# A change to a kernel

A Trainium2 kernel in raw Bass. Each change is traced through the code before it is run; then its result is given, and at the end why.

## The inputs

From the reference program:

~~~python
kernel_name = 'mk_gnn_preln_d4_gnn_r32_3f9e62'
~~~

The reference program's inputs, by name, type and shape:

~~~text
x: float32 [3125, 64]
src: int32 [53125]
dst: int32 [53125]
edge_attr_32: float32 [53125, 32]
edge_attr_64: float32 [53125, 64]
edge_weight: float32 [53125]
edge_weight_n2: float32 [53125]
L0_gnn_u: float32 [16, 1]
L0_gnn_W1: float32 [97, 128]
L0_gnn_b1: float32 [128]
L0_gnn_W2: float32 [128, 64]
L0_gnn_b2: float32 [64]
L1_gnn_W: float32 [64, 512]
L1_gnn_att_src: float32 [8, 64]
L1_gnn_att_dst: float32 [8, 64]
L1_gnn_bias: float32 [64]
L2_gnn_W1_msg: float32 [192, 64]
L2_gnn_b1_msg: float32 [64]
L2_gnn_W2_msg: float32 [64, 64]
L2_gnn_b2_msg: float32 [64]
L2_gnn_W1_upd: float32 [128, 64]
L2_gnn_b1_upd: float32 [64]
L2_gnn_W2_upd: float32 [64, 64]
L2_gnn_b2_upd: float32 [64]
L3_gnn_W: float32 [64, 64]
L3_gnn_b: float32 [64]
L3_gnn_deg_coeff: float32 [2]
L3_gnn_coeff_param: float32 [3]
L3_gnn_scale_param: float32 [1]
~~~

## The kernel

This version passes the check below. Parts that the changes do not touch are left out, as marked.

~~~python
import concourse.bass as bass
from concourse import mybir
# ... lines 3 to 8 stand in the diff
AX = mybir.AxisListType
P = 128
N = 3125
E = 53125
NT = 25
NP = NT * P
M = N + E
J = 440
L = P * J
SORT_W = 512
SORT_L = P * SORT_W
CP = L // SORT_W
TB = 44
NBLK = J // TB
RING = 2
BIG = 3.4028235e38
KEY_ONE = 1 << 28
D = 64
H = 8
WIN = 16
NWIN = 196
ACC_W = 200
IB = 12
BODIES = 54
ITEMS = IB * BODIES
IBW = 16
# ... lines 35 to 40 stand in the diff
FLAT = TB + 1
SETTLE = 10
EARLY = TB // 2
LEFT = 6
ROUNDS = NBLK // RING
# ... lines 46 to 50 left out
LAST = ((0, 24), (24, 12), (36, 8))
# ... lines 52 to 54 left out
PAIRS = [(2 * i, min(2, NT - 2 * i)) for i in range((NT + 1) // 2)]
def pairs_of(group):
    w, n = group
    return (n + 1) // 2, D * min(n, 2)
def pair_cols(t, w, n, k):
    return t[:, w + 2 * k:w + min(2 * k + 2, n), :].rearrange("p w d -> p (w d)")
# ... lines 61 to 66 stand in the diff
    def __init__(self, name, sb, dram):
        self.name = name
        self.keep = sb("keep" + name, [P, J])
        self.after = sb("after" + name, [P, J])
# ... lines 71 to 76 left out
        self.key = dram("key" + name, (SORT_L,), I32)
# ... lines 78 to 80 left out
def build(nc, a, out):
    top = ExitStack()
    with top:
        K = Kern()
        K.nc, K.a, K.out = nc, a, out
        K.semaphores, K.gathers = [], []
        def sb(n, s, d=F32):
            return top.enter_context(nc.sbuf_tensor(n, s, d))
        def dram(n, s, d=F32):
            return nc.dram_tensor(n, s, d, kind="Internal").ap()
        K.ident = sb("ident", [P, P])
        K.x = sb("x", [P, NT, D])
        K.hn = sb("hn", [P, NT, D])
        K.by_src = Order("s", sb, dram)
        K.by_dst = Order("d", sb, dram)
        K.meta = sb("meta", [P, J, 2], I32)
        K.st = sb("st", [P, D])
        K.nodes = sb("nodes", [P, J])
        K.keepc = sb("keepc", [CP, SORT_W])
        K.nxc = sb("nxc", [CP, 1])
        K.nmc = sb("nmc", [CP, 2])
        K.node0c = sb("node0c", [CP, 1], I32)
        K.nodec = sb("nodec", [CP, SORT_W])
        K.base = sb("base", [P, J])
        K.co = sb("co", [P, 5])
        K.co_parts = sb("co_parts", [P, 8])
        K.item_out = sb("item_out", [1, BODIES, IBW], I32)
        K.body_w = sb("body_w", [1, BODIES], I32)
        K.item_slot = sb("item_slot", [1, BODIES, IBW], I32)
        K.item_first = sb("item_first", [1, BODIES], I32)
        K.srct = sb("srct", [P, J], I32)
        K.cid = sb("cid", [P, SORT_W], I32)
        K.pcol = sb("pcol", [P, 1], I32)
        K.iot = sb("iot", [P, NP])
        K.sums0 = dram("sums0", (L, D))
        K.sums2 = dram("sums2", (L, D))
        K.sums3 = dram("sums3", (L, D))
        K.rowsd = dram("rowsd", (P, J, RE), I32)
        K.recp = dram("recp", (L, RE), I32)
        K.pairs = dram("pairs", (SORT_L,), I32)
        K.share = dram("share", (NP,))
        K.tab1 = dram("tab1", (NP, R1))
        K.tab2 = dram("tab2", (2 * NP, R2))
# ... lines 124 to 129 stand in the diff
                K.first = FirstList(first)
                sort_sources(K)
                layer0_pass(K)
            layer0_finish(K)
            with nc.sbuf_tensor("F", [P, H, SORT_W], F32) as K.F, \
                    nc.sbuf_tensor("item_rel", [P, ITEMS], F32) as K.item_rel, \
                    nc.sbuf_tensor("sel", [P, 4, ITEMS], F32) as K.sel:
                with nc.sbuf_tensor("atp", [P, J, 2 * H], F32) as K.atp, Phase(K, "l1g") as rows:
                    K.l1 = SourceRows(rows)
# ... lines 139 to 141 left out
                with nc.sbuf_tensor("acc", [P, ACC_W, D + 1], F32) as K.acc, Phase(K, "l1t") as tail:
# ... lines 143 to 147 left out
            with nc.sbuf_tensor("wh", [P, NT, R3], F32) as K.wh:
                with Phase(K, "l2o") as ph:
# ... lines 150 to 152 left out
                with Phase(K, "l3o") as ph:
                    T = Layer3Tail(ph)
                    layer3_gather(K, T)
# ... lines 156 to 162 stand in the diff
        if after != n + 1:
            sp.sem_clear(range(first, n + 1))
# ... lines 165 to 171 stand in the diff
    def __enter__(self):
        return self
    def __exit__(self, kind, *rest):
        if kind is None and self.meet:
# ... lines 176 to 192 left out
class Phase:
    def __init__(self, K, name):
        self.K, self.nc, self.name, self.st = K, K.nc, name, ExitStack()
# ... lines 196 to 200 left out
    def sb(self, n, s, d=F32):
        return self.st.enter_context(self.nc.sbuf_tensor(f"{self.name}_{n}", s, d))
    def ps(self, n, s=(P, 512), d=F32):
        return self.st.enter_context(self.nc.psum_tensor(f"{self.name}_{n}", list(s), d))
    def sem(self, n):
        s = self.nc.alloc_semaphore(name=f"{self.name}_{n}")
        self.K.semaphores.append(s)
        return s
    def gather_sem(self, n):
        return self.K.gathers.pop(0) if self.K.gathers else (self.sem(n), 0)
    def sems(self, *names):
        return [self.sem(n) for n in names]
class FirstList:
    def __init__(self, ph):
# ... lines 215 to 217 left out
        self.ranked, self.loaded, ph.K.by_src.indexed = ph.sems("ranked", "loaded", "indexed")
def sort_sources(K):
    nc = K.nc
    W = SORT_W
    with Phase(K, "sorts") as ph:
        raw = ph.sb("raw", [P, W], I32)
        X = [ph.sb("x0", [P, W]), ph.sb("x1", [P, W])]
# ... lines 225 to 230 left out
        loaded, step, turned, copied, done_, stored = ph.sems("loaded", "step", "turned", "copied", "done", "stored")
# ... lines 232 to 237 left out
        with Step(nc, pool_ahead=True) as block:
            @block.gpsimd
            def _(pool):
# ... lines 241 to 246 left out
                nc.gpsimd.affine_select(out=K.ident[:, :], in_=K.ident[:, :], compare_op=ALU.not_equal, fill=1.0,
                                        base=0, pattern=[[-1, P]], channel_multiplier=1).then_inc(framed, 1)
# ... lines 249 to 269 left out
            def _(pe):
                for i in range(AHEAD):
                    edges.project(nc, pe, i)
                pe.wait_ge(framed, 1)
                for m in range(len(turns)):
                    turn_blocks(nc, pe, turns[m], banks, K.ident[:, :], step, turned)
                    for i in units_after(m):
                        edges.project(nc, pe, i)
# ... lines 278 to 334 left out
def sort_network(v, dve, X, banks, side, sgn, flip, neg, step, copied, turns):
# ... lines 336 to 338 left out
    ready = None
# ... lines 340 to 388 left out
    m, c, ready, d = turn
# ... lines 390 to 396 left out
    m, c, ready, d = turn
# ... lines 398 to 401 left out
def sort_destinations(K):
    nc = K.nc
    W = SORT_W
    with Phase(K, "sortd") as ph:
        raw = ph.sb("raw", [P, W], I32)
        node = ph.sb("node", [P, 2, W], I32)
        other = ph.sb("other", [P, 2, W], I32)
        X = [ph.sb("x0", [P, 2 * W]), ph.sb("x1", [P, 2 * W])]
# ... lines 410 to 415 left out
        loaded, step, turned, copied, done_, stored = ph.sems("loaded", "step", "turned", "copied", "done", "stored")
        turns = []
        with Step(nc, pool_ahead=True) as block:
# ... lines 419 to 434 left out
            def _(pe):
                for m in range(len(turns)):
                    turn_blocks(nc, pe, turns[m], banks, K.ident[:, :], step, turned)
            @block.scalar
            def _(act):
                for m in range(len(turns)):
                    keep_partners(nc, act, turns[m], banks, side, turned, copied)
            @block.sync
            def _(sp):
                sp.dma_start(raw[:, :], K.a["nodesd"].rearrange("(p f) -> p f", p=P)).then_inc(loaded, 16)
                sp.dma_start(other[:, 0, :], K.a["srcs"].rearrange("(p f) -> p f", p=P)).then_inc(loaded, 16)
                sp.dma_start(other[:, 1, :], K.a["edge_bits"].rearrange("(p f) -> p f", p=P)).then_inc(loaded, 16)
                sp.wait_ge(done_, 1)
                sp.dma_start(K.pairs.rearrange("(p f) -> p f", p=P), node[:, 0, :]).then_inc(stored, 16)
                sp.dma_start(K.by_dst.key.rearrange("(p f) -> p f", p=P), node[:, 1, :]).then_inc(stored, 16)
                sp.wait_ge(stored, 32)
# ... lines 451 to 458 left out
        self.stored = [ph.sem(f"edges_stored{s}") for s in range(STAGES)]
        self.blank, self.laid, self.listed, self.projected, self.kept, self.done = ph.sems(
            "edge_blank", "laid", "listed", "projected", "kept", "edges_done")
# ... lines 462 to 476 left out
        for (first, _), landed in zip(LOADS, self.fetched):
# ... lines 478 to 514 left out
def list_setup(K, by):
    nc = K.nc
    with Phase(K, "set" + by.name) as ph:
# ... lines 518 to 527 left out
        node = ph.sb("node", [P, J])
# ... lines 529 to 531 left out
        turned = ph.sb("turned", [P, J + 1])
# ... lines 533 to 542 left out
        rows = [ph.ps(f"rows{i}", (P, 3 * 512)).rearrange("p (w j) -> p w j", j=512) for i in range(2)]
        after_p = ph.ps("after_p")
        keyed, loaded, hot, fetched, counted, begun, shifted, stored, blank = ph.sems(
# ... lines 546 to 551 left out
        keep, after, node0, fk, nm = by.keep, by.after, by.node0, by.fk, by.nm
        with Step(nc, pool_ahead=True) as block:
# ... lines 554 to 566 left out
            def _(dve):
# ... lines 568 to 635 left out
                for w, n in groups:
# ... lines 637 to 639 left out
                    v.scalar_tensor_tensor(held[:, ws], K.iot[:, ws], f[:, 0:1], past[:, ws], ALU.is_gt, ALU.subtract).then_inc(hot, 1)
# ... lines 641 to 658 left out
            def _(pe):
                for t, (w, n) in enumerate(groups):
                    pe.wait_ge(hot, t + 1)
                    if t >= 2:
                        pe.wait_ge(counted, t - 1)
                    for i in range(n):
                        last = nc.tensor.matmul(rows[t % 2][:, i, 0:J + 1], held[:, (w + i) * P:(w + i + 1) * P], turned[:, :],
                                                start=True, stop=True)
                    last.then_inc(fetched, 1)
# ... lines 668 to 670 left out
def rounds(engine, body, n=None):
    body(0, True)
    with engine.Fori(1, n or NBLK // RING) as it:
        body(it, False)
class Ring:
    def __init__(self, ph, width, dt=F32, size=RING, rows=True):
        self.size = size
        self.rows = ph.sb("rows", [P, size, TB, width], dt) if rows else None
        gathered = [ph.gather_sem(f"gathered{s}") for s in range(size)]
        self.gathered = [sem for sem, base in gathered]
        self.base = [base for sem, base in gathered]
# ... lines 682 to 693 stand in the diff
            nc.gpsimd.indirect_dma_start(
                out=ring.rows[:, s, j, :], out_offset=None, in_=table,
                in_offset=bass.IndirectOffsetOnAxis(ap=index(b, s, j), axis=axis)
            ).then_inc(landed, 16)
def pieces(ring, last):
    whole = [(b, 0, TB, ring.gathered[b % RING], ring.base[b % RING] + (b // RING + 1) * TB * 16) for b in range(NBLK - 1)]
    return whole + [(NBLK - 1, c, n, sem, base + n * 16) for (c, n), (sem, base) in zip(LAST, last)]
def seg_masks(v, keep, js, kb, mb=None, nb=None, mk=None):
    v.tensor_copy(kb[:, :], keep[:, js])
# ... lines 703 to 712 left out
def layer0_pass(K):
    nc = K.nc
    half = D // 2
    with Phase(K, "l0g") as ph:
        rows = ph.sb("rows", [P, J, R0], I32)
        K.bound = ph.sb("bound", [P, J])
        gathered = [ph.sem(f"gathered{b}") for b in range(NBLK)]
        K.gathers, K.recent = [(k, TB * 16) for k in gathered], list(gathered)
        begun = ph.sem("begun")
        list_setup(K, K.by_src)
        with Step(nc, pool_ahead=True) as block:
            @block.gpsimd
            def _(pool):
                pool.wait_ge(K.edges.done, 1)
                pool.wait_ge(K.by_src.indexed, 1)
                pool.sem_inc(begun, 1)
                for j in range(J):
                    nc.gpsimd.indirect_dma_start(
                        out=rows[:, j, :], out_offset=None, in_=K.a["rec_s"],
                        in_offset=bass.IndirectOffsetOnAxis(ap=K.by_src.ent[:, j:j + 1], axis=0)
                    ).then_inc(gathered[j // TB], 16)
# ... lines 734 to 744 left out
def layer0_sums(K, rows, gathered):
    nc = K.nc
    half = D // 2
    with Phase(K, "l0s") as ph:
# ... lines 749 to 752 left out
        sums = ph.sb("sums", [P, TB, D])
        blank, filled, scanned, packed = ph.sems("blank", "filled", "scanned", "packed")
        stored = ph.sem("stored")
        out = K.sums0.rearrange("(p j) d -> p j d", p=P)
        with Step(nc, pool_ahead=True) as block:
            @block.sync
            def _(sp):
                for b in range(NBLK):
                    sp.wait_ge(packed, b + 1)
                    sp.dma_start(out[:, b * TB:(b + 1) * TB, :], sums[:, :, :]).then_inc(stored, 16)
                K.edges.wait_stored(sp)
                sp.wait_ge(stored, NBLK * 16)
            @block.scalar
            def _(act):
                def fill(b):
                    s, js = b % RING, slice(b * TB, (b + 1) * TB)
# ... lines 769 to 815 left out
def collect(K, by, table, nsum, res, pool_ahead=False):
    nc = K.nc
    with Phase(K, "col" + table.tensor.name) as ph:
# ... lines 819 to 830 left out
        ready, begun, made, pm, got = ph.sems("ready", "begun", "made", "pm", "got")
        K.recent = K.recent + [got]
        nm, fk, end = by.nm, by.fk, by.end
        with Step(nc, pool_ahead) as block:
            @block.gpsimd
            def _(pool):
                pool.wait_ge(ready, 1)
                pool.sem_inc(begun, 1)
                for w in range(NT):
                    nc.gpsimd.indirect_dma_start(out=res[:, w, :], out_offset=None, in_=table,
                                                 in_offset=bass.IndirectOffsetOnAxis(ap=end[:, w:w + 1], axis=0)).then_inc(got, 16)
            @block.tensor
            def _(pe):
# ... lines 844 to 849 left out
                for w in range(NT):
                    last = nc.tensor.matmul(bp[w // 7][:, w % 7 * (D + 1):(w % 7 + 1) * (D + 1)], sel[:, w * P:(w + 1) * P], car[:, :],
# ... lines 852 to 901 left out
def node_dense(K, name, feat, F, w1, hid, func, b1, w2, put, w1d=None, pool_ahead=False, send=None, after=None):
# ... lines 903 to 905 left out
    with Phase(K, name) as ph:
# ... lines 907 to 912 left out
        turned, moved, second, used = ph.sems("turned", "moved", "second", "used")
        two = w2 is not None
        if two:
            first, acted = ph.sems("first", "acted")
        if two or w1 is not None:
            loaded = ph.sem("loaded")
        nl = (w1 is not None) + 2 * two
        C = D if two else hid
# ... lines 921 to 990 left out
            def _(dve):
                for t, (w, n) in enumerate(groups):
                    dve.wait_ge(second, t + 1)
                    put(nc.vector, slice(w, w + n), pc[t % 2][:, 0:n * C].rearrange("p (w c) -> p w c", c=C)).then_inc(used, 1)
                    if after is not None:
                        nc.vector.drain()
                        after(nc.vector, slice(w, w + n), n)
class Normalise:
    def __init__(self, K, ph):
        self.K = K
# ... lines 1001 to 1033 left out
            def _(act):
                act.wait_ge(self.spread, 1)
                nc.scalar.sqrt(var[:, :], var[:, :]).then_inc(self.rooted, 1)
def layer0_finish(K):
# ... lines 1038 to 1044 left out
        loaded = ph.sem("loaded")
# ... lines 1046 to 1051 left out
            def _(sp):
                sp.dma_start(b2[:, :], K.a["L0_gnn_b2"].unsqueeze(0).to_broadcast([P, D])).then_inc(loaded, 16)
                sp.dma_start(u0[:, :], K.a["L0_gnn_u"][0:1, :].to_broadcast([P, 1])).then_inc(loaded, 16)
# ... lines 1055 to 1080 left out
    with Phase(K, "t1") as ph:
        W = ph.sb("W", [D, H, D])
# ... lines 1083 to 1085 left out
        tab = ph.sb("tab", [P, NT, R1])
        loaded = ph.sem("loaded")
        with Step(nc, True) as block:
            @block.sync
            def _(sp):
                sp.dma_start(W[:, :, :], K.a["L1_gnn_W"].rearrange("k (h c) -> k h c", h=H)).then_inc(loaded, 16)
                for i, n in enumerate(("L1_gnn_att_src", "L1_gnn_att_dst")):
                    sp.dma_start(at[:, i], K.a[n].unsqueeze(0).to_broadcast([D, H, D])).then_inc(loaded, 16)
# ... lines 1094 to 1114 left out
            def _(sp):
                sp.wait_ge(past, 1)
                renew_semaphores(K, sp)
                sp.wait_ge(tabled, 16 * NG)
                sp.sem_inc(renewed, 1)
class EdgeRows:
    def __init__(self, ph):
        had = len(ph.K.semaphores)
        self.ring = Ring(ph, RE, I32)
        self.ordered = ph.sem("ordered")
        self.stored = [ph.sem(f"stored{s}") for s in range(RING)]
        self.past, self.tabled, self.renewed = ph.sems("past", "tabled", "renewed")
        self.sems = ph.K.semaphores[had:]
def store_edges(K, nc, pool, cols, s, count):
    pool.wait_ge(K.rows.ring.gathered[s], count)
    nc.gpsimd.dma_start(K.rowsd[:, cols, :], K.rows.ring.rows[:, s]).then_inc(K.rows.stored[s], 16)
def early_edges(K, first, n):
    nc = K.nc
    ring = K.rows.ring
    with Step(nc, meet=False) as block:
        @block.gpsimd
        def _(pool):
            if first == RING * TB:
                pool.wait_ge(K.rows.ordered, 1)
                K.edges.wait_stored(pool)
                pool.sem_inc(ring.begun, 1)
            else:
                pool.sem_inc(K.rows.past, 1)
            for c in range(first, first + n):
# ... lines 1144 to 1147 left out
                ).then_inc(ring.gathered[s], 16)
def remaining_edges(K):
    nc = K.nc
    ring, stored = K.rows.ring, K.rows.stored
    with Step(nc, meet=False) as block:
        @block.gpsimd
        def _(pool):
            def gather(b, it, s, between):
                pool.wait_ge(stored[s], (it - 1) * 16)
                pool.sem_inc(ring.begun, 1)
                for j in range(TB):
# ... lines 1159 to 1163 left out
                    ).then_inc(ring.gathered[s], 16)
            def store(it, s):
                store_edges(K, nc, pool, slice((it * RING + s) * TB, (it * RING + s + 1) * TB), s, it * TB * 16)
            for c in range(2 * RING * TB - LEFT, 2 * RING * TB):
                nc.gpsimd.indirect_dma_start(
                    out=ring.rows[:, 1, c % TB, :], out_offset=None, in_=K.recp,
                    in_offset=bass.IndirectOffsetOnAxis(ap=K.by_dst.ent[:, c:c + 1], axis=0)
                ).then_inc(ring.gathered[1], 16)
            for it in range(2, ROUNDS):
                gather(it * RING, it, 0, (it - 1, 1))
                gather(it * RING + 1, it, 1, (it, 0))
            gather(0, ROUNDS, 0, (ROUNDS - 1, 1))
            gather(1, ROUNDS, 1, None)
def src_to_tiles(K):
    nc = K.nc
    with Phase(K, "s2t") as ph:
        keyc = ph.sb("keyc", [CP, SORT_W], I32)
# ... lines 1181 to 1196 stand in the diff
                dve.wait_ge(loaded, 32)
                v.tensor_scalar(nodei[:, :], keyc[:, :], 13, None, ALU.logical_shift_right)
                v.tensor_scalar(srci[:, :], keyc[:, :], 0xFFF, None, ALU.bitwise_and)
                v.tensor_scalar(nxt[:, :], nxt[:, :], 12, 1, ALU.logical_shift_right, ALU.bitwise_and)
                v.drain()
                v.tensor_scalar(keyc[:, :], keyc[:, :], 12, 1, ALU.logical_shift_right, ALU.bitwise_and)
# ... lines 1203 to 1208 stand in the diff
                v.tensor_copy(K.node0c[:, :], nodei[:, 0:1])
                v.drain()
                v.tensor_tensor(K.nmc[:, 0:1], K.keepc[:, 0:1], same[:, :], ALU.mult)
                v.tensor_tensor(K.nmc[:, 1:2], K.nxc[:, :], same[:, :], ALU.mult)
                dve.wait_ge(turned, 1)
                v.tensor_copy(K.srct[:, :].rearrange("q (p g) -> q g p", g=4),
                              turn[:, :].rearrange("q (g p) -> q g p", g=4)[:, :, 0:CP])
            @block.tensor
            def _(pe):
                pe.wait_ge(ready, 1)
                for g in range(4):
                    last = nc.tensor.transpose(turn[:, g * P:g * P + CP], srcf[:, g * P:(g + 1) * P], K.ident[0:CP, 0:CP])
                last.then_inc(turned, 1)
class SourceRows:
    def __init__(self, ph):
# ... lines 1224 to 1232 stand in the diff
            pool.wait_ge(K.rows.renewed, 1)
            def ready(b, s, it):
                if it:
# ... lines 1236 to 1251 stand in the diff
        key = ph.sb("key", [P, J], I32)
        loaded = ph.sem("loaded")
        with Step(nc, True) as block:
            @block.sync
            def _(sp):
                sp.dma_start(key[:, :], K.by_dst.key[0:L].rearrange("(p j) -> p j", p=P)).then_inc(loaded, 16)
            @block.vector
            def _(dve):
                dve.wait_ge(loaded, 16)
                nc.vector.tensor_scalar(K.by_dst.ent[:, :], key[:, :], 0xFFFF, None, ALU.bitwise_and)
                nc.vector.drain().then_inc(K.rows.ordered, 1)
def layer1_softmax(K):
    nc = K.nc
    W = SORT_W
    with Phase(K, "l1s") as ph:
        A = ph.sb("A", [CP, 2 * H, W])
        F = K.F[0:CP]
        first = ph.sb("first", [P, R1])
# ... lines 1270 to 1274 left out
        last = ph.sb("last", [CP, H])
# ... lines 1276 to 1280 left out
        turned, taken, got, made, crossed, ready, expd, begin, begun = ph.sems(
            "turned", "taken", "got", "made", "crossed", "ready", "expd", "begin", "begun")
        with Step(nc, True) as block:
            @block.gpsimd
            def _(pool):
                pool.wait_ge(begin, 1)
                pool.sem_inc(begun, 1)
                nc.gpsimd.indirect_dma_start(out=first[0:CP, :], out_offset=None, in_=K.tab1,
                                             in_offset=bass.IndirectOffsetOnAxis(ap=K.node0c[:, 0:1], axis=0)).then_inc(got, 16)
            @block.tensor
            def _(pe):
                for s in range(RING):
                    pe.wait_ge(K.l1.kept[s], NBLK // RING)
                for r in range(2 * H):
# ... lines 1295 to 1298 left out
                    lt.then_inc(turned, 1)
                pe.wait_ge(made, 1)
                for i in range(2):
                    nc.tensor.matmul(small[0:H, i * P:i * P + CP], nmb[:, i, :], K.ident[0:CP, 0:CP], start=True, stop=True)
                nc.tensor.transpose(small[0:H, 2 * P:2 * P + CP], last[:, :], K.ident[0:CP, 0:CP]).then_inc(crossed, 1)
                pe.wait_ge(made, 2)
# ... lines 1305 to 1310 left out
            def _(act):
                for h in range(H):
                    act.wait_ge(ready, h + 1)
                    nc.scalar.activation(F[:, h, :], F[:, h, :], ACT.Exp).then_inc(expd, 1)
                for s in range(RING):
                    act.wait_ge(K.l1.stored[s], NBLK // RING * 16)
# ... lines 1317 to 1386 left out
def layer1_items(K):
    nc = K.nc
    HI = ITEMS // 2
    with Phase(K, "l1i") as ph:
# ... lines 1391 to 1398 left out
        first = ph.sb("first", [1, BODIES])
        slot = ph.sb("slot", [1, ITEMS])
        place = ph.sb("place", [1, ITEMS])
# ... lines 1402 to 1405 left out
        far, loaded, compared, counted, selected, spread = ph.sems(
            "far", "loaded", "compared", "counted", "selected", "spread")
        with Step(nc, act_ahead=True) as block:
            @block.sync
            def _(sp):
                st = K.by_dst.startd.rearrange("(w s) -> w s", s=WIN)
                sp.wait_ge(far, 1)
                with nc.allow_non_contiguous_dma(reason="one value per window"):
                    sp.dma_start(wst[:, 0:1], st[1:1 + P, 0:1]).then_inc(loaded, 16)
                    sp.dma_start(wst[0:NWIN - 1 - P, 1:2], st[1 + P:NWIN, 0:1]).then_inc(loaded, 16)
# ... lines 1416 to 1483 left out
def layer1_spread(K, T):
    nc = K.nc
    HI = ITEMS // 2
    with Phase(K, "l1x") as ph:
        bank = [ph.ps(f"bank{i}") for i in range(4)]
        spread, kept = ph.sems("spread", "kept")
        with Step(nc, True) as block:
            @block.sync
            def _(sp):
                sp.dma_start(T.bias[:, :], K.a["L1_gnn_bias"].unsqueeze(0).to_broadcast([P, D])).then_inc(T.biased, 16)
                sp.dma_start(T.W2[:, :].rearrange("k (i d) -> k i d", i=2),
                             K.a["L2_gnn_W1_msg"][D:3 * D, :].rearrange("(i k) d -> k i d", i=2)).then_inc(T.loaded, 16)
                sp.dma_start(T.b2[:, 0:D], K.a["L2_gnn_b1_msg"].unsqueeze(0).to_broadcast([P, D])).then_inc(T.loaded, 16)
                sp.wait_ge(T.blank, 1)
                for i in range(2):
                    sp.dma_start(T.W[i * D:(i + 1) * D, :, i * D:(i + 1) * D],
                                 K.a["L1_gnn_W"].rearrange("k (h c) -> k h c", h=H)).then_inc(T.loaded, 16)
# ... lines 1501 to 1512 left out
            def _(pe):
                for n in range(2 * H):
                    if n >= 4:
                        pe.wait_ge(kept, n - 3)
                    h, i = n // 2, n % 2
                    for g in range(4):
                        lt = nc.tensor.matmul(bank[n % 4][:, 0:HI], K.F[0:CP, h, g * P:(g + 1) * P],
                                              K.sel[0:CP, g, i * HI:(i + 1) * HI], start=(g == 0), stop=(g == 3))
                    lt.then_inc(spread, 1)
            @block.scalar
            def _(act):
                for n in range(2 * H):
                    h, i = n // 2, n % 2
                    act.wait_ge(spread, n + 1)
                    nc.scalar.copy(K.item_ex[:, h, i * HI:(i + 1) * HI], bank[n % 4][:, 0:HI]).then_inc(kept, 1)
def layer1_sums(K):
    nc = K.nc
    with Phase(K, "l1a") as ph:
        g = ph.sb("g", [P, 2, (IB + 1) * (D + 1)])
        place = ph.ps("place", (P, 512))[:, 0:2 * IB * WIN].rearrange("p (b i w) -> p b i w", b=2, i=IB)
        ranks = ph.ps("ranks", (P, 512))[:, 0:WIN]
        wt = ph.sb("wt", [P, 2, IB, H, WIN])
        zero = K.cid[0:1, :].bitcast(BF16)[:, 0:512]
        pa = [ph.ps(f"pa{b}", (P, IB * P)) for b in range(2)]
        used = [t[:, :].rearrange("p (w d) -> p w d", d=P)[:, :, 0:D + 1] for t in pa]
        fetched = [ph.sem(f"fetched{b}") for b in range(2)]
        weighed, multiplied, added, zeroed = ph.sems("weighed", "multiplied", "added", "zeroed")
        with Step(nc, True) as block:
            @block.sync
            def _(sp):
                sp.wait_ge(zeroed, 1)
                def body(it, first):
                    for b in range(2):
                        n = it * 2 + b
                        t, = values(nc, K.item_first[0:1, bass.ds(n, 1)], mybir.EngineType.SP, J - IB)
                        if not first:
                            sp.wait_ge(multiplied, n - 1)
                        sp.dma_start(g[:, b, 0:IB * (D + 1)], K.g1[:, bass.ds(t, IB), :].rearrange("p i d -> p (i d)")).then_inc(fetched[b], 16)
                rounds(sp, body, BODIES // 2)
            @block.tensor
            def _(pe):
                pe.wait_ge(zeroed, 1)
                def body(it, first):
# ... lines 1556 to 1573 left out
            def _(dve):
# ... lines 1575 to 1582 left out
                def add(n, b):
                    w, = values(nc, K.body_w[0:1, bass.ds(n, 1)], mybir.EngineType.DVE, ACC_W - IB)
                    dve.wait_ge(multiplied, n + 1)
                    sums = K.acc[:, bass.ds(w, IB), :]
# ... lines 1587 to 1603 left out
class Layer1Tail:
    def __init__(self, K, ph):
        self.W = ph.sb("W", [P, H, 2 * D])
        self.bias, self.b2, self.W2 = K.base[:, 0:D], K.base[:, D:D + R2], K.base[0:D, D + R2:D + 2 * R2]
        self.biased, self.loaded, self.blank = ph.sems("biased", "loaded", "blank")
SETS = ((0, 4), (4, 4), (8, 3), (11, 2))
NS = len(SETS)
TABS = 3
def layer1_tail(K, T):
# ... lines 1613 to 1620 left out
    with Phase(K, "l1f") as ph:
# ... lines 1622 to 1629 left out
        tab = ph.sb("tab", [P, TABS, 4, R2])
# ... lines 1631 to 1633 left out
        scaled, turned, moved, headed, kept, returned = ph.sems("scaled", "turned", "moved", "headed", "kept", "returned")
        added, spread, rooted, normed, turned2, moved2 = ph.sems("added", "spread", "rooted", "normed", "turned2", "moved2")
        second, tabled = ph.sems("second", "tabled")
        stored = [ph.sem(f"stored{i}") for i in range(TABS)]
        last = NT % 2 and len(PAIRS) - 1
        def wide_of(u):
            return D if u == last else P
        K.tab2_stored = [(stored[i], 32 * len(range(i, len(quads), TABS))) for i in range(TABS)]
        with Step(nc, pool_ahead=True) as block:
            @block.sync
            def _(sp):
                rows = lambda t: t.rearrange("(w p) r -> p w r", p=P)
                for q, (w, n) in enumerate(quads):
                    sp.wait_ge(tabled, q + 1)
                    i = q % TABS
                    sp.dma_start(rows(K.tab2[0:NP, 0:D])[:, w:w + n, :], tab[:, i, 0:n, 0:D]).then_inc(stored[i], 16)
# ... lines 1650 to 1655 stand in the diff
                for t in range(NS + 2):
                    if t < NS:
                        p0, n = SETS[t]
                        for u in range(p0, p0 + n):
                            w, k = PAIRS[u]
                            pe.wait_ge(scaled, u + 1)
                            for i in range(2):
# ... lines 1663 to 1667 left out
                                lt.then_inc(turned, 1)
                    if 1 <= t <= NS:
# ... lines 1670 to 1672 left out
                        if s >= 1:
                            pe.wait_ge(kept, s)
# ... lines 1675 to 1690 left out
                    if 1 <= t <= NS:
                        s = t - 1
                        pe.wait_ge(kept, s + 1)
# ... lines 1694 to 1798 left out
        loaded, d1, d2, a1, a2 = ph.sems("loaded", "d1", "d2", "a1", "a2")
        with Step(nc, meet=False) as block:
            @block.sync
            def _(sp):
                row = lambda n, k: K.a[n].unsqueeze(0).to_broadcast([P, k])
                sp.dma_start(co[:, 0:3], row("L3_gnn_coeff_param", 3)).then_inc(loaded, 16)
                sp.dma_start(co[:, 4:6], row("L3_gnn_deg_coeff", 2)).then_inc(loaded, 16)
                sp.dma_start(co[:, 6:7], row("L3_gnn_scale_param", 1)).then_inc(loaded, 16)
                sp.wait_ge(loaded, 48)
# ... lines 1808 to 1842 left out
            def _(act):
                act.wait_ge(d1, 1)
                nc.scalar.activation(z, z, ACT.Exp).then_inc(a1, 1)
                nc.scalar.activation(K.co[:, 4:5], K.co[:, 4:5], ACT.Exp).then_inc(a1, 1)
                nc.scalar.activation(co[:, 0:3], co[:, 0:3], ACT.Exp).then_inc(a1, 1)
                act.wait_ge(d2, 1)
                nc.scalar.activation(z, z, ACT.Ln).then_inc(a2, 1)
                nc.scalar.activation(K.co[:, 4:5], K.co[:, 4:5], ACT.Ln).then_inc(a2, 1)
class Layer2Tail:
    def __init__(self, K, ph):
        self.sums = ph.sb("sums", [P, TB, D])
# ... lines 1854 to 1856 left out
        self.own = flat_wh[:, 0:cols]
# ... lines 1858 to 1872 left out
        self.stored, self.shared, self.folded = ph.sems("stored", "shared", "folded")
# ... lines 1874 to 1880 left out
        loaded, turned, blank, laid, made, counted = ph.sems("loaded", "turned", "blank", "laid", "made", "counted")
        with Step(nc, meet=False) as block:
# ... lines 1883 to 1901 left out
            def _(pe):
                pe.wait_ge(loaded, 13 * 16)
                nc.tensor.transpose(turn[0:D, 0:D], W2m[:, :], K.ident[0:D, 0:D]).then_inc(turned, 1)
                pe.wait_ge(laid, 1)
                nc.tensor.matmul(prod[:, 0:D], wide[:, :], low[:, :], start=True, stop=True)
                nc.tensor.matmul(prod[0:2, D:2 * D], T.b2w[:, :], low[:, :], start=True, stop=True).then_inc(made, 1)
                pe.wait_ge(T.folded, 1)
# ... lines 1909 to 1944 left out
        ring = Ring(ph, R2)
# ... lines 1946 to 1948 left out
        turn, own = pair[:, 0:512], pair[:, 512:]
        at = ph.sb("at", [P, 2 * P])
        shared, turned, moved, projected = ph.sems("shared", "turned", "moved", "projected")
# ... lines 1952 to 1954 left out
        sums = T.sums
        first = ph.sb("first", [P, R2])
        q = ph.sb("q", [P, D])
        blank = ph.sem("blank")
        got, spread, mixed, acted, scanned, packed, kept, trailed = ph.sems(
            "got", "spread", "mixed", "acted", "scanned", "packed", "kept", "trailed")
        last = [ph.gather_sem(f"last{i}") for i in range(len(LAST))]
        stored = T.stored
        fetched, freed = ([ph.sem(f"{n}{s}") for s in range(RING)] for n in ("fetched", "freed"))
        out = K.sums2.rearrange("(p j) d -> p j d", p=P)
        parts = pieces(ring, last)
# ... lines 1966 to 1969 left out
        with Step(nc, pool_ahead=True) as block:
# ... lines 1971 to 2123 left out
        made, crossed, carry, kept, joined = ph.sems("made", "crossed", "carry", "kept", "joined")
        averaged, turned, moved, first, acted, second = ph.sems("averaged", "turned", "moved", "first", "acted", "second")
        spread, rooted, normed, turned3, moved3, third = ph.sems("spread", "rooted", "normed", "turned3", "moved3", "third")
        added, summed, tabled, stored = ph.sems("added", "summed", "tabled", "stored")
        K.tab3_stored = (stored, NG * 16)
# ... lines 2129 to 2131 left out
        with Step(nc, pool_ahead=True) as block:
            @block.gpsimd
            def _(pool):
                pool.wait_ge(T.stored, T.stores * 16)
                for w in range(NT):
                    nc.gpsimd.indirect_dma_start(out=res[:, w, :], out_offset=None, in_=K.sums2,
                                                 in_offset=bass.IndirectOffsetOnAxis(ap=by.end[:, w:w + 1], axis=0)).then_inc(got[w // 4], 16)
            @block.sync
            def _(sp):
                rows = lambda t: t.rearrange("(w p) r -> p w r", p=P)
                for g, (w, n) in enumerate(GROUPS):
                    sp.wait_ge(tabled, g + 1)
                    sp.dma_start(rows(K.tab3n[:, 0:R3])[:, w:w + n, :], wh[:, w:w + n, :]).then_inc(stored, 16)
                sp.wait_ge(*K.tab3_stored)
# ... lines 2146 to 2359 left out
        self.sums = ph.sb("sums", [P, TB, D])
        self.scale = ph.sb("scale", [P, NT])
        self.stored, = ph.sems("stored")
# ... lines 2363 to 2367 left out
        ring = Ring(ph, R3)
# ... lines 2369 to 2371 left out
        sums, stored = T.sums, T.stored
        first = ph.sb("first", [P, R3])
# ... lines 2374 to 2382 left out
        last = [ph.gather_sem(f"last{i}") for i in range(len(LAST))]
        freed = [ph.sem(f"freed{s}") for s in range(RING)]
        out = K.sums3.rearrange("(p j) d -> p j d", p=P)
        parts = pieces(ring, last)
# ... lines 2387 to 2390 left out
        with Step(nc, pool_ahead=True) as block:
            @block.gpsimd
            def _(pool):
                pool.wait_ge(*K.tab3_stored)
                nc.gpsimd.indirect_dma_start(out=first[:, :], out_offset=None, in_=K.tab3,
                                             in_offset=bass.IndirectOffsetOnAxis(ap=K.by_src.node0n[:, 0:1], axis=1)).then_inc(got, 16)
                def ready(b, s, it):
                    if it:
                        pool.wait_ge(freed[s], it)
                gather_blocks(nc, pool, ring, K.tab3, lambda b, s, j: K.by_src.other[:, b * TB + j:b * TB + j + 1], ready, last, axis=1)
            @block.sync
            def _(sp):
                for i, (b, c0, n, landed, count) in enumerate(parts):
                    sp.wait_ge(packed, i + 1)
                    sp.dma_start(out[:, b * TB + c0:b * TB + c0 + n, :], sums[:, c0:c0 + n, :]).then_inc(stored, 16)
# ... lines 2406 to 2502 left out
        made, crossed, carry, done, stored = ph.sems("made", "crossed", "carry", "done", "stored")
        with Step(nc) as block:
            @block.gpsimd
            def _(pool):
                pool.wait_ge(T.stored, T.stores * 16)
                for w in range(NT):
                    nc.gpsimd.indirect_dma_start(out=res[:, w, :], out_offset=None, in_=K.sums3,
                                                 in_offset=bass.IndirectOffsetOnAxis(ap=by.end[:, w:w + 1], axis=0)).then_inc(got[w // 4], 16)
# ... lines 2511 to 2557 left out
            def _(sp):
                for t, (w, n) in enumerate(GROUPS):
                    sp.wait_ge(done, t + 1)
                    if w + n < NT:
                        sp.dma_start(K.out[w * P:(w + n) * P, :].rearrange("(w p) d -> p w d", p=P), K.x[:, w:w + n, :]).then_inc(stored, 16)
                    else:
                        sp.dma_start(K.out[w * P:N, :], K.x[0:N - w * P, w, :]).then_inc(stored, 16)
                sp.wait_ge(stored, NG * 16)
# ... lines 2566 to 2582 left out
        body = np.concatenate([c.view(i32).reshape(E, -1) for c in columns] + [other.reshape(E, 1)], axis=1)
# ... lines 2584 to 2599 left out
~~~

## The check

Each version is built for the chip and then run in the instruction-level simulator with its race detector on. The run must end, and the outputs must be finite and agree with the reference within bounds. A version can fail by a data race, a semaphore race, a deadlock, NaN or inf, wrong values, a read of memory that it has not written, or a refusal by the build. The simulator fills memory that was never written with NaN and refuses most reads of bytes that still belong to an earlier tile.

## Change 1, to the kernel above

~~~diff
--- before.py
+++ after.py
@@ -3,6 +3,7 @@
 from contextlib import ExitStack
 F32 = mybir.dt.float32
 BF16 = mybir.dt.bfloat16
+F16 = mybir.dt.float16
 I32 = mybir.dt.int32
 ALU = mybir.AluOpType
 ACT = mybir.ActivationFunctionType
@@ -35,6 +36,8 @@
 R0 = 36
 RE = 66
 R1 = 82
+C2 = D + 17
+SPLITS = 3
 R2 = 128
 R3 = 2 * (D + 1)
 R3N = 3 * (D + 1)
@@ -61,6 +64,14 @@
 SIDE = NBLK
 CARRY_AT = (2, 4)
 NORMED = 3
+HOT_COLS = 6
+HOT_SLOTS = 6
+MIDDLE = NT * P // 2
+BLOCK_HOT = [HOT_COLS] + [2 * HOT_COLS] * (NBLK - 1)
+HOT_SETS = [(b, TB - n + c) for b, n in enumerate(BLOCK_HOT) for c in range(0, n, HOT_COLS)]
+HOT_AHEAD = 3
+def sets_through(b):
+    return sum(BLOCK_HOT[:b + 1]) // HOT_COLS
 class Kern:
     pass
 class Order:
@@ -124,6 +135,7 @@
         K.tab3 = dram("tab3", (NP * R3N // R3, R3))
         K.tab3n = K.tab3.rearrange("a b -> (a b)").rearrange("(n r) -> n r", r=R3N)
         K.g1 = dram("g1", (P, J, D + 1))
+        K.row1 = dram("row1", (L,), F16)
         with Phase(K, "ep") as ph:
             K.rows = EdgeRows(ph)
             with Phase(K, "first") as first:
@@ -156,7 +168,9 @@
                     layer3_tail(K, T)
 def renew_semaphores(K, sp):
     kept = {k.num for k in K.rows.sems + K.recent}
-    old = [k for k in K.semaphores if k.num not in kept]
+    retire(K, sp, [k for k in K.semaphores if k.num not in kept])
+    K.semaphores = K.rows.sems + K.recent
+def retire(K, sp, old):
     nums = sorted(k.num for k in old)
     first = nums[0]
     for n, after in zip(nums, nums[1:] + [-1]):
@@ -165,7 +179,6 @@
             first = after
     for k in old:
         K.nc.release_semaphore(k)
-    K.semaphores = K.rows.sems + K.recent
 class Step:
     def __init__(self, nc, pool_ahead=False, meet=True, act_ahead=False):
         self.nc, self.pool_ahead, self.meet, self.act_ahead = nc, pool_ahead, meet, act_ahead
@@ -682,12 +695,12 @@
         self.begun = ph.sem("begun")
 def block_cols(it, s, size=RING):
     return bass.ds((it * size + s) * TB, TB)
-def gather_blocks(nc, pool, ring, table, index, ready, last=None, axis=0):
+def gather_blocks(nc, pool, ring, table, index, ready, last=None, axis=0, hot=None):
     for b in range(NBLK):
         s, it = b % ring.size, b // ring.size
         ready(b, s, it)
         pool.sem_inc(ring.begun, 1)
-        for j in range(TB):
+        for j in range(TB - (hot[b] if hot else 0)):
             landed = ring.gathered[s]
             if last is not None and b == NBLK - 1:
                 landed = [sem for (c, n), (sem, base) in zip(LAST, last) if c <= j < c + n][0]
@@ -1181,16 +1194,20 @@
         nodei = ph.sb("nodei", [CP, SORT_W], I32)
         srci = ph.sb("srci", [CP, SORT_W], I32)
         srcf = ph.sb("srcf", [CP, SORT_W])
+        srch = ph.sb("srch", [CP, SORT_W], F16)
         nxt = ph.sb("nxt", [CP, 1], I32)
         same = ph.sb("same", [CP, 1])
         turn = ph.ps("turn")
-        loaded, ready, turned = ph.sems("loaded", "ready", "turned")
+        loaded, ready, turned, centred, listed = ph.sems("loaded", "ready", "turned", "centred", "listed")
         with Step(nc, True) as block:
             @block.sync
             def _(sp):
                 sp.dma_start(keyc[:, :], K.pairs[0:L].rearrange("(p j) -> p j", p=CP)).then_inc(loaded, 16)
                 with nc.allow_non_contiguous_dma(reason="one value per partition"):
                     sp.dma_start(nxt[:, :], K.pairs[SORT_W:SORT_W + L].rearrange("(p j) -> p j", p=CP)[:, 0:1]).then_inc(loaded, 16)
+                sp.wait_ge(centred, 1)
+                sp.dma_start(K.row1.rearrange("(p j) -> p j", p=CP), srch[:, :]).then_inc(listed, 16)
+                sp.wait_ge(listed, 16)
             @block.vector
             def _(dve):
                 v = nc.vector
@@ -1203,6 +1220,7 @@
                 v.tensor_copy(K.nodec[:, :], nodei[:, :])
                 v.tensor_copy(srcf[:, :], srci[:, :])
                 v.drain().then_inc(ready, 1)
+                v.tensor_scalar(srch[:, :], srcf[:, :], -float(MIDDLE), None, ALU.add).then_inc(centred, 1)
                 v.tensor_copy(K.keepc[:, :], keyc[:, :])
                 v.tensor_copy(K.nxc[:, :], nxt[:, :])
                 v.tensor_tensor(same[:, :], K.nodec[:, 0:1], K.nodec[:, SORT_W - 1:], ALU.is_equal)
@@ -1224,9 +1242,11 @@
         self.ring = Ring(ph, R1)
         self.kept = [ph.sem(f"kept{s}") for s in range(RING)]
         self.stored = [ph.sem(f"stored{s}") for s in range(RING)]
+        self.reloaded, self.placed = ph.sems("reloaded", "placed")
 def layer1_gather(K):
     nc = K.nc
     ring, kept, stored = K.l1.ring, K.l1.kept, K.l1.stored
+    tab = K.F[:, :, :].rearrange("p h w -> p (h w)")[:, 0:NT * R1].rearrange("p (t r) -> p t r", r=R1)
     with Step(nc, meet=False) as block:
         @block.gpsimd
         def _(pool):
@@ -1236,16 +1256,104 @@
                     pool.wait_ge(kept[s], it)
                     pool.wait_ge(stored[s], it * 16)
             store_edges(K, nc, pool, slice(RING * TB, (RING + 1) * TB), 0, TB * 16)
-            gather_blocks(nc, pool, ring, K.tab1, lambda b, s, j: K.srct[:, b * TB + j:b * TB + j + 1], ready)
+            gather_blocks(nc, pool, ring, K.tab1, lambda b, s, j: K.srct[:, b * TB + j:b * TB + j + 1], ready, hot=BLOCK_HOT)
+        @block.sync
+        def _(sp):
+            sp.dma_start(tab, K.tab1.rearrange("(w p) r -> p w r", p=P)).then_inc(K.l1.reloaded, 16)
         @block.scalar
         def _(act):
-            def body(it, first):
-                for s in range(RING):
-                    act.wait_ge(ring.gathered[s], ring.base[s] + (it + 1) * TB * 16)
-                    act.dma_start(K.g1[:, block_cols(it, s), :], ring.rows[:, s, :, 0:D + 1]).then_inc(stored[s], 16)
-                    nc.scalar.copy(K.atp[:, block_cols(it, s), :], ring.rows[:, s, :, D + 1:D + 17]).then_inc(kept[s], 1)
-            rounds(act, body)
+            for b in range(NBLK):
+                s, it = b % RING, b // RING
+                js = slice(b * TB, (b + 1) * TB)
+                act.wait_ge(K.l1.placed, sets_through(b))
+                act.wait_ge(ring.gathered[s], ring.base[s] + sum(TB - BLOCK_HOT[c] for c in range(s, b + 1, RING)) * 16)
+                act.dma_start(K.g1[:, js, :], ring.rows[:, s, :, 0:D + 1]).then_inc(stored[s], 16)
+                nc.scalar.copy(K.atp[:, js, :], ring.rows[:, s, :, D + 1:D + 17]).then_inc(kept[s], 1)
+    before = len(K.semaphores)
     layer1_items(K)
+    hot_rows(K, tab)
+    K.passed = K.semaphores[before:]
+def hot_rows(K, tab):
+    nc = K.nc
+    ring = K.l1.ring
+    width = HOT_COLS * P
+    with Phase(K, "l1h") as ph:
+        parts = ph.sb("parts", [P, NT, SPLITS, C2], BF16)
+        line = ph.sb("line", [P, HOT_AHEAD, width], F16)
+        hot = ph.sb("hot", [P, HOT_SLOTS, width], BF16)
+        node = ph.sb("node", [P, NT])
+        own = ph.sb("own", [P, 1])
+        zero = ph.sb("zero", [1, 512], BF16)
+        sums = [ph.ps(f"sums{i}", (P, HOT_COLS // 2 * 512))[:, :].rearrange("p (c w) -> p c w", w=512) for i in range(2)]
+        split, made, used, summed = ph.sems("split", "made", "used", "summed")
+        listed = [ph.sem(f"listed{i}") for i in range(HOT_AHEAD)]
+        def part(c):
+            return slice(c % 2 * SPLITS * C2, (c % 2 + 1) * SPLITS * C2)
+        with Step(nc, meet=False) as block:
+            @block.sync
+            def _(sp):
+                for k, (b, j) in enumerate(HOT_SETS):
+                    if k >= HOT_AHEAD:
+                        sp.wait_ge(made, (k - HOT_AHEAD + 1) * NT)
+                    first = (b * TB + j) * P
+                    sp.dma_start(line[:, k % HOT_AHEAD, :], K.row1[first:first + width].unsqueeze(0).to_broadcast([P, width])
+                                 ).then_inc(listed[k % HOT_AHEAD], 16)
+            @block.tensor
+            def _(pe):
+                pe.wait_ge(split, 1)
+                for k in range(len(HOT_SETS)):
+                    if k >= 2:
+                        pe.wait_ge(K.l1.placed, k - 1)
+                    for i in range(HOT_COLS // 2):
+                        nc.tensor.matmul(sums[k % 2][:, i, 0:2 * SPLITS * C2], zero[:, 0:P], zero[:, 0:2 * SPLITS * C2], start=True, stop=False)
+                    for t in range(NT):
+                        pe.wait_ge(made, k * NT + t + 1)
+                        for c in range(HOT_COLS):
+                            last = nc.tensor.matmul(sums[k % 2][:, c // 2, part(c)], hot[:, (k * NT + t) % HOT_SLOTS, c * P:(c + 1) * P],
+                                                    parts[:, t].rearrange("p s r -> p (s r)"), start=False, stop=t == NT - 1 and c % 2 == 1)
+                        last.then_inc(summed if t == NT - 1 else used, 1)
+            @block.vector
+            def _(dve):
+                v = nc.vector
+                def place(k):
+                    b, j = HOT_SETS[k]
+                    s, it = b % RING, b // RING
+                    dve.wait_ge(summed, k + 1)
+                    if it:
+                        dve.wait_ge(K.l1.kept[s], it)
+                        dve.wait_ge(K.l1.stored[s], it * 16)
+                    for i in range(HOT_COLS // 2):
+                        last = v.tensor_reduce(ring.rows[:, s, j + 2 * i:j + 2 * i + 2, 0:C2],
+                                               sums[k % 2][:, i, 0:2 * SPLITS * C2].rearrange("p (c s r) -> p c r s", c=2, s=SPLITS),
+                                               AX.X, ALU.add)
+                    last.then_inc(K.l1.placed, 1)
+                v.memset(zero[:, :], 0.0)
+                v.tensor_copy(own[:, :], K.pcol[:, :])
+                v.drain()
+                v.tensor_scalar(node[:, :], K.iot[:, 0:NP:P], own[:, 0:1], -float(MIDDLE), ALU.add, ALU.add)
+                dve.wait_ge(K.l1.reloaded, 16)
+                for i in range(SPLITS):
+                    v.tensor_copy(parts[:, :, i, :], tab[:, :, 0:C2])
+                    v.drain()
+                    if i < SPLITS - 1:
+                        v.tensor_tensor(tab[:, :, 0:C2], tab[:, :, 0:C2], parts[:, :, i, :], ALU.subtract)
+                        v.drain()
+                v.drain().then_inc(split, 1)
+                for k in range(len(HOT_SETS)):
+                    dve.wait_ge(listed[k % HOT_AHEAD], (k // HOT_AHEAD + 1) * 16)
+                    for t in range(NT):
+                        n = k * NT + t
+                        if n >= HOT_SLOTS:
+                            m = n - HOT_SLOTS
+                            if m % NT == NT - 1:
+                                dve.wait_ge(summed, m // NT + 1)
+                            else:
+                                dve.wait_ge(used, m - m // NT + 1)
+                        v.tensor_scalar(hot[:, n % HOT_SLOTS, :], line[:, k % HOT_AHEAD, :], node[:, t:t + 1], None, ALU.is_equal
+                                        ).then_inc(made, 1)
+                    if k:
+                        place(k - 1)
+                place(len(HOT_SETS) - 1)
 def edge_order(K):
     nc = K.nc
     with Phase(K, "eo") as ph:
@@ -1650,6 +1758,7 @@
                     sp.dma_start(rows(K.tab2[NP:, D:])[:, w:w + n, :], tab[:, i, 0:n, D:]).then_inc(stored[i], 16)
                 for sem, count in K.tab2_stored:
                     sp.wait_ge(sem, count)
+                retire(K, sp, K.passed)
             @block.tensor
             def _(pe):
                 pe.wait_ge(T.loaded, 64)
~~~

### Trace

1. The diff, in order.
- F16, C2=81, SPLITS=3 and the HOT constants. BLOCK_HOT is 6, then 12 nine times, so there are (6+108)/6 = 19 sets.
- DRAM `row1` (L, F16).
- `renew_semaphores` is split, giving `retire`.
- `gather_blocks` gathers TB−hot[b] columns.
- `src_to_tiles` gains `srch`, `centred`, `listed` and a DMA to row1.
- `SourceRows` gains `reloaded` and `placed`. `layer1_gather` reloads tab1 into K.F, and ACT becomes a static loop.
- `hot_rows` adds parts, line, hot, node, own, zero and six PSUM banks.
- `layer1_tail` retires `K.passed` on SP.

2. row1. `srch = srcf - 1600` follows the drain that increments `ready`. The drain also covers srcf, so the read is fresh. SP waits `centred` 1, stores 110×512 = 56320 = L elements and waits `listed` 16. Node numbers 0..3199 become −1600..1599, and F16 holds integers exactly up to 2048. The output is in SBUF, so the narrow PSUM write rule does not apply. All of row1 has landed before SP issues any later broadcast.

3. Does the edge order match? In `srct`, partition q, column 4p+g holds edge p·512+g·128+q, which is column·128+q. The line for a set starts at `(b * TB + j) * P` and is 768 long. Slice c therefore holds column j+c with q as its offset. As lhsT, hot[:, c*P:(c+1)*P] has nodes on partitions and edges as output rows. The order matches.

4. Gather counts. Block 0 gathers 38 columns, the others 32. ACT for b=0 waits base+608, for b=1 base+512, for b=2 base+(38+32)·16 = base+1120, and for b=9 base+5·32·16 = base+2560. The pool cannot start b+2 until `kept` and `stored` of b, so no later increment can fill a count. Block 0 starts its hot columns at 38, block 1 at 32 and 38. Gathered and placed columns together cover 0..43 exactly.

5. `placed`. sets_through gives 1, 3, 5, ..., 19. DVE increments once per set, on its last reduce. Attaching the increment to the third reduce covers the earlier two, as the Trainium skill's vector engine page describes an in-order engine. `place` for block 2 waits kept[0] 1 and stored[0] 16 before it overwrites slot 0. ACT produces both for block 0 after placed 1, so no cycle arises here.

6. Mask ring, 6 slots. n=6 gives m=0 and waits used 1. n=30 gives m=24 and waits summed 1. n=31 gives m=25 and waits used 25, which is 24 from set 0 plus one. The last n is 474: m=468, m//25=18, used 451 = 18·24+19, and tile 18 of set 18 is its nineteenth. Each wait names its own reader.

7. PE and DVE cycle. PE set 2 waits placed 1; place(0) follows the masks of set 1, whose PE work needs no `placed`. PE set 3 waits placed 2, from place(1) after the masks of set 2. The last set is placed after the loop. SP line k=3 waits made 25, the end of set 0, and k=18 waits made 400. Each line slot has its own semaphore, with counts 16, 32 and so on. No cycle is found.

8. PSUM. Each bank holds 2·243 = 486 fp32, under 512. The zero matmul with start=True clears the bank's bits, writes zeros and sets the bits over those 486 columns on all 128 rows. Later matmuls with start=False add. This is the safe form for two groups in a bank, by the Trainium skill's PSUM page. Two tensors of three banks use six of eight. `place(k-1)` reads the opposite half from PE's set k, and PE set k+1 waits placed k before touching that half.

9. Operands. `zero` is [1,486] against [1,128], both bf16. The mask op has an F16 input, fp32 scalar and bf16 output. The reduce has one PSUM input and an fp32 SBUF output [P,2,81]. All are legal. Three bf16 parts carry 24 bits of an fp32 value, and a 0/1 mask with one hit restores it. Drains separate each copy and subtraction. Column 81 of a hot ring row stays unwritten, but ACT reads only 0:65 and 65:81.

10. Do padding nodes bring 0·NaN? Hot rows now multiply every table row, 3125..3199 included. The writers of those rows are left out. The gathers already admit padding edges, but nothing printed settles the padding rows.

11. K.F as `tab`: 25·82 = 2050 of 4096 columns. SP loads it after `sp.wait_ge(tabled, 16 * NG)`, and DVE waits reloaded 16. Softmax writes F later. Its PE begins with kept[s] ≥ 5, which needs placed 19, hence every matmul and reduce of `hot_rows`; this also covers reuse of the freed SBUF and PSUM despite meet=False. Whether `layer1_items` uses K.F as scratch is not printed.

12. Can `layer1_items` stop DVE? Its Step has `act_ahead=True` and the default pool_ahead=False. ACT block 0 now needs placed 1, which DVE gives only in `hot_rows`, after that Step. If the meeting includes the pool, the pool is held at block 2 by kept[0] and the kernel hangs. The body of `__exit__` is left out, as is any ACT work of the items. The hang is conditional on unseen lines.

13. `retire(K, sp, K.passed)`. The old waits lie before softmax's meeting of the other engines, so they precede the clear. The new danger is reuse: the Step has pool_ahead=True, and the pool may reach layer 2 after the same tab2_stored counts that SP waits. If layer 2's `begun` or `got` reuses a retired number, its increment is not ordered with the clear. Unlike `renewed`, nothing printed tells the pool. Number allocation and the layer 2 pool block are left out, so no collision is established.

14. Space. l1h needs 12150+4608+9216 bytes plus about 1.1 KiB, near 27 KiB. Softmax in the same enclosing context has A alone at 32 KiB. It fits beside the same neighbours.

15. Weighing: counts, layouts, banks and slot reuse all close. The riskiest new access is the overwrite of ring rows by `place`, closed by `dve.wait_ge(K.l1.stored[s], it * 16)` with the `kept` wait. The open points are the meeting of step 12, first if real, and the reuse of step 13. Neither follows from printed lines alone. The forecast is a pass, with limited confidence.

Verdict before the run: it passes the check (chance of passing: 61 in 100).

### Result

The version failed with a data race.

~~~text
RaceCondition: Single-core race (core 0)
WRITE(l1s_mb) without proper synchronization with prior op READ(l1h_sums0) which is DVE instruction #1665, but this WRITE is only synchronized with DVE instructions through #1661.
Prior Instruction I-10466 : DVE TensorReduce wait:S[l1g_stored1]>=64 out=[dt.float32@l1g_rows_set+6724:[[7216, 128], [82, 2], [1, 81]]] in=[dt.float32@l1h_sums0_set:[[1536, 128], [243, 2], [1, 81], [81, 3]]] op=AluOpType.add axis=AxisListType.X 
Current Instruction I-10581 : DVE TensorScalarPtr out=[dt.float32@l1s_mb_set:[[512, 110], [1, 512]]] in=[dt.float32@keepc_set:[[512, 110], [1, 512]], 2, -1] op0=AluOpType.mult reverse0=False op1=AluOpType.add reverse1=False apply_transpose=False is_tensor_scalar_addr=False is_scalar_tensor_tensor=False is_tensor_tensor_scan=False negate_second_output=False 
~~~

## Trying a fix

The message sets the write of `l1s_mb` in `layer1_softmax`, instruction I-10581, against a read of `l1h_sums0` by DVE #1665, I-10466. The read's output offset 6724 is 82·82, so ring column 82: slot 1, column 38. That is the first reduce of `place(18)`. Both tensors are likely on one PSUM bank, since `l1h` frees its banks before the softmax phase. DVE last synchronised at `summed` 19; PE reached it after `made` 475, so only through the last mask, #1661. `place(17)` then issues #1662 to #1664 and `place(18)` #1665 to #1667. The added Step with `meet=False` ends there, with no wait on them. A repair can complete all six reduces before DVE enters the next phase. One drain after the last `place` does so at the source, for every bank and buffer given back; a drain inside the softmax would leave the cure outside its phase.

~~~diff
--- before.py
+++ after.py
@@ -1355,4 +1355,5 @@
                         place(k - 1)
                 place(len(HOT_SETS) - 1)
+                v.drain()
 def edge_order(K):
     nc = K.nc
~~~

The drain follows all six late reduces in DVE's queue, so the write of `l1s_mb` comes after #1665 and its neighbours. It needs no semaphore, changes no count or space, and cannot wait on another engine beyond what the reduces already awaited. PE enters the softmax behind `kept`, hence behind `placed` 19. The main risk is a second fault hidden so far: numbers freed by `retire` and taken by the pool's work in layer 2, where the printed lines show no order with the clear. Chance of passing: 77 in 100.

The patched version passed the check.

The pass confirms that the drain orders the late reduces before softmax's DVE writes; the patched version was not run on a chip. It cures the fault and gives up no part of the change. "DVE last synchronised at `summed` 19" is false: `place(18)` then waits `kept` 4 and `stored` 64, though these add no newer DVE instruction. That both tensors share a bank rests on left-out lines, as the try's "likely" admits.

## Why change 1 failed

The deciding rule is the message's: in the check, queue order on DVE alone does not order a write after an earlier read. Before the change, `layer1_items` came last in `layer1_gather`, and its Step kept the default `meet=True`.

The drain is a true ordering. On a chip harm is unlikely: the Trainium skill's PSUM page gives DVE a strict FIFO queue, and its vector engine page a pipeline flush after each op. The stale case measured there is a read after a write, and one intervening op removes it.

The trace in hindsight. Step 11 went wrong. It said that softmax's PE wait on `kept` "also covers reuse of the freed SBUF and PSUM despite meet=False". That wait holds PE alone. Step 15 carried the error on when it said that banks and slot reuse all close and left this hand-over out of its open points. No step asked what DVE itself had pending when it entered softmax. The printed end of `hot_rows`, a bare `place(len(HOT_SETS) - 1)` under `Step(nc, meet=False)`, showed reads of PSUM with no drain after them. The same function uses `v.drain()` between its own dependent operations, and `edge_order` ends on one.

Step 12's conditional hang is not real here: the patched version ran to its end. The reuse suspected in step 13 stands unchanged in the patched version, as does step 10's padding question; the check accepted both there. The counts in steps 4, 6 and 7 recount correctly.

To carry over. When a phase with its own PSUM or SBUF tensors ends without a meeting of the engines, check each engine's last accesses against every engine's first writes in the next phase, its own included; for the race detector, a wait held by another engine does not order a write whose own engine has not waited behind it.
